# A change to a kernel

A Trainium2 kernel in raw Bass. Each change is traced through the code before it is run; then its result is given, and at the end why.

## The inputs

From the reference program:

~~~python
kernel_name = 'mk_adaln_d4_jaxref_r8_67c218'
~~~

The reference program's inputs, by name, type and shape:

~~~text
L0_attn_u: float32 [1, 2048, 128]
L0_attn_W_in: float32 [128, 2320]
L0_attn_conv_w: float32 [256, 4]
L0_attn_conv_b: float32 [256]
L0_attn_delta_param: float32 [16]
L0_attn_W_gate: float32 [128, 256]
L0_attn_norm_w: float32 [256]
L0_attn_W_out: float32 [256, 128]
L0_ffn_Wg: float32 [8, 128]
L0_ffn_W1: float32 [8, 512, 128]
L0_ffn_b1: float32 [8, 512]
L0_ffn_W2: float32 [8, 128, 512]
L0_ffn_b2: float32 [8, 128]
L0_c: float32 [1, 128]
L0_wmod: float32 [128, 768]
L1_attn_W_write: float32 [128, 128]
L1_attn_W_read: float32 [128, 128]
L1_attn_decay: float32 []
L1_attn_log_alpha: float32 []
L1_ffn_ln_g: float32 [128]
L1_ffn_ln_b: float32 [128]
L1_ffn_bn_g: float32 [128]
L1_ffn_bn_b: float32 [128]
L1_ffn_bn_mean: float32 [128]
L1_ffn_bn_var: float32 [128]
L1_ffn_Wr: float32 [128, 8]
L1_ffn_br: float32 [8]
L1_ffn_W_down: float32 [8, 128, 64]
L1_ffn_b_down: float32 [8, 64]
L1_ffn_W_up: float32 [8, 64, 128]
L1_ffn_b_up: float32 [8, 128]
L1_c: float32 [1, 128]
L1_wmod: float32 [128, 768]
L2_attn_Wq: float32 [8, 128, 128]
L2_attn_bq: float32 [8, 128]
L2_attn_Wk: float32 [8, 128, 128]
L2_attn_bk: float32 [8, 128]
L2_attn_Wv: float32 [8, 128, 128]
L2_attn_bv: float32 [8, 128]
L2_attn_Wo: float32 [8, 128, 128]
L2_attn_bo: float32 [8, 128]
L2_attn_ln1_s: float32 [8, 128]
L2_attn_ln1_b: float32 [8, 128]
L2_attn_Wf1: float32 [8, 128, 512]
L2_attn_bf1: float32 [8, 512]
L2_attn_Wf2: float32 [8, 512, 128]
L2_attn_bf2: float32 [8, 128]
L2_attn_ln2_s: float32 [8, 128]
L2_attn_ln2_b: float32 [8, 128]
L2_ffn_w_gate: float32 [352, 128]
L2_ffn_w_up: float32 [352, 128]
L2_ffn_w_down: float32 [128, 352]
L2_c: float32 [1, 128]
L2_wmod: float32 [128, 768]
L3_attn_W_in: float32 [128, 256]
L3_attn_W_xproj: float32 [128, 128]
L3_attn_W_dt: float32 [64, 128]
L3_attn_b_dt: float32 [128]
L3_attn_W_out: float32 [128, 128]
L3_attn_b_out: float32 [128]
L3_attn_W_res: float32 [128, 32]
L3_attn_A_log: float32 [16]
L3_ffn_gate_w: float32 [16, 128]
L3_ffn_gate_bias: float32 [16]
L3_ffn_Wg: float32 [16, 64, 128]
L3_ffn_Wu: float32 [16, 64, 128]
L3_ffn_Wd: float32 [16, 128, 64]
L3_ffn_Ws_g: float32 [128, 128]
L3_ffn_Ws_u: float32 [128, 128]
L3_ffn_Ws_d: float32 [128, 128]
L3_c: float32 [1, 128]
L3_wmod: float32 [128, 768]
~~~

## The kernel

This version passes the check below. Parts that the changes do not touch are left out, as marked.

~~~python
from contextlib import ExitStack
import numpy as np
import concourse.bass as bass
from concourse import mybir
P = 128
T = 2048
CH = 512
NCH = T // CH
NT = T // P
ALU = mybir.AluOpType
ACT = mybir.ActivationFunctionType
F32 = mybir.dt.float32
AX_X = mybir.AxisListType.X
AX_XY = mybir.AxisListType.XY
class Stage:
# ... lines 16 to 20 left out
    def __exit__(self, *exc):
        if exc[0] is None:
            self.zero_semaphores()
        return self.ctx.__exit__(*exc)
    def sb(self, name, *shape):
        return self.ctx.enter_context(self.nc.sbuf_tensor(f"{self.name}_{name}", list(shape), F32))
    def ps(self, name, *shape):
        return self.ctx.enter_context(self.nc.psum_tensor(f"{self.name}_{name}", list(shape), F32))
    def sem(self, name):
        s = self.ctx.enter_context(self.nc.semaphore(f"{self.name}_{name}"))
        self.sems.append(s)
        return s
    def zero_semaphores(self):
        for s in self.sems:
            self.nc.sync.sem_clear(s)
        self.nc.all_engine_barrier()
class Chain:
    def __init__(self, eng, sem):
        self.eng, self.sem, self.n = eng, sem, 0
    def link(self, ins):
        self.n += 1
        ins.then_inc(self.sem, 1)
        self.eng.wait_ge(self.sem, self.n)
def ch(j):
    return slice(j * CH, (j + 1) * CH)
def over(ap, n, axis=1):
    shape = list(ap.shape)
    return ap.unsqueeze(axis).broadcast_to(shape[:axis] + [n] + shape[axis:])
COLS = {"-1": -1.0, "1e-8": 1e-8, "1e-10": 1e-10, "ln_eps": 1e-5, "l2_eps": 1e-6, "rms_eps": 1.1920928955078125e-07,
        "one": 1.0}
def constant_parts():
    i = np.arange(P)
    row = lambda v: np.broadcast_to(np.asarray(v, np.float32), (P, len(v)))
# ... lines 54 to 61 left out
    lags = np.concatenate([np.maximum(i[None, :] - 1 - i[:, None], 0), np.broadcast_to(i, (P, P)),
                           (P - 1 - i)[:, None]], 1)
    return {
        "mean": np.full((P, P), 1.0 / P),
# ... lines 66 to 73 left out
        "eps32": row([1e-10] * 16 + [0.0] * 16),
        "h0": row(np.concatenate([0.01 * np.cos(phase), 0.01 * np.sin(phase)])),
        "cols": row(list(COLS.values())),
    }
class Constants:
    def __init__(self, tile):
        self.part, at = {}, 0
        for name, part in constant_parts().items():
            width = part.shape[1]
# ... lines 83 to 88 stand in the diff
    def col(self, name):
        k = list(COLS).index(name)
        return self.part["cols"][:, k:k + 1]
def load(nc, pairs, name):
    with Stage(nc, name) as st:
        loaded = st.sem("loaded")
        with nc.Block() as block:
            @block.sync
            def _(sp):
                for to, src in pairs[0::2]:
                    sp.dma_start(to, src).then_inc(loaded, 16)
                sp.wait_ge(loaded, 16 * len(pairs))
            @block.scalar
            def _(act):
                for to, src in pairs[1::2]:
                    act.dma_start(to, src).then_inc(loaded, 16)
def stage_modulation(nc, c, conds, wmods, mod):
    with Stage(nc, "mod") as st:
# ... lines 107 to 113 left out
        loaded, silu, done, step = st.sem("loaded"), st.sem("silu"), st.sem("done"), st.sem("step")
        with nc.Block() as block:
            @block.sync
            def _(sp):
                for layer in range(4):
                    sp.dma_start(cond[:, layer:layer + 1], conds[layer].rearrange("a d -> d a")).then_inc(loaded, 16)
                for layer in range(4):
                    sp.dma_start(w[:, layer], wmods[layer]).then_inc(loaded, 16)
            @block.scalar
            def _(act):
                act.wait_ge(loaded, 16 * 8)
                nc.scalar.activation(ex[:], cond[:], ACT.Exp, scale=-1.0).then_inc(silu, 1)
            @block.vector
            def _(dve):
# ... lines 128 to 130 left out
                chain.link(nc.vector.reciprocal(ex[:], ex[:]))
# ... lines 132 to 144 left out
            def _(pe):
                pe.wait_ge(silu, 2)
                for layer in range(4):
                    for k in range(6):
                        last = nc.tensor.matmul(ps[:, layer * 6 + k:layer * 6 + k + 1], w[:, layer, k * P:(k + 1) * P],
                                                act_c[:, layer:layer + 1], start=True, stop=True)
                last.then_inc(done, 1)
def stage_norm(nc, c, name, x, out, gain, shift, eps):
    with Stage(nc, name) as st:
        sq = st.sb("sq", P, T)
        var, root, r2, ve, rstd = [st.sb(n, P, NT) for n in "var root r2 ve rstd".split()]
        mean = [st.ps(f"mean{j}", P, CH) for j in range(NCH)]
        p_var = st.ps("p_var", P, NT)
        p_r = [st.ps(f"p_r{b}", P, CH) for b in range(3)]
        mean_done, centered, squared, var_done, var_read, log_done, root_done, step, rstd_done, spread, scaled = [
            st.sem(n) for n in ("mean_done centered squared var_done var_read log_done root_done step rstd_done "
                                "spread scaled").split()]
        with nc.Block() as block:
            @block.tensor
            def _(pe):
                for j in range(NCH):
                    nc.tensor.matmul(mean[j][:], c.mean, x[:, ch(j)], start=True, stop=True).then_inc(mean_done, 1)
                for t in range(NT):
                    if t % 4 == 0:
                        pe.wait_ge(squared, t // 4 + 1)
                    last = nc.tensor.matmul(p_var[:, t:t + 1], sq[:, t * P:(t + 1) * P], c.mean[:, 0:1], start=True, stop=True)
                last.then_inc(var_done, 1)
                pe.wait_ge(rstd_done, 1)
                for t in range(NT):
# ... lines 174 to 176 left out
                    last = nc.tensor.matmul(p_r[j % 3][:, (t % 4) * P:(t % 4 + 1) * P], rstd[:, t:t + 1].broadcast_to([P, P]),
# ... lines 178 to 181 left out
            def _(act):
                nc.scalar.preload_act_table_set("natural_log_exp_and_others")
                for j in range(NCH):
                    act.wait_ge(centered, j + 1)
                    nc.scalar.activation(sq[:, ch(j)], out[:, ch(j)], ACT.Square).then_inc(squared, 1)
                act.wait_ge(var_read, 1)
                nc.scalar.activation(root[:], var[:], ACT.Ln).then_inc(log_done, 1)
                act.wait_ge(log_done, 1)
                nc.scalar.activation(root[:], root[:], ACT.Exp, scale=-0.5).then_inc(root_done, 1)
            @block.vector
            def _(dve):
                chain = Chain(dve, step)
                for j in range(NCH):
                    dve.wait_ge(mean_done, j + 1)
                    nc.vector.tensor_tensor(out[:, ch(j)], x[:, ch(j)], mean[j][:], ALU.subtract).then_inc(centered, 1)
# ... lines 197 to 209 left out
DS = 64
DH = 16
def stage_conv(nc, c, h, w_x, conv_w, conv_b, xc):
    with Stage(nc, "conv") as st:
# ... lines 214 to 216 left out
        zeroed, projected, copied, step, summed = [st.sem(n) for n in "zeroed projected copied step summed".split()]
        with nc.Block() as block:
            @block.tensor
            def _(pe):
                for k in range(2):
                    for j in range(NCH):
                        nc.tensor.matmul(ps[k * NCH + j][:], w_x[:, k * P:(k + 1) * P], h[:, ch(j)],
                                         start=True, stop=True).then_inc(projected, 1)
# ... lines 225 to 255 left out
def stage_ssm(nc, c, x, h, xc, w_b, w_c, w_dt, w_gate, w_out, delta, gate):
    with Stage(nc, "ssm") as st:
# ... lines 258 to 278 left out
            def _(act):
                nc.scalar.preload_act_table_set("natural_log_exp_and_others")
            @block.vector
            def _(dve):
                nc.vector.memset(state[:], 0.0).then_inc(start, 1)
# ... lines 284 to 292 left out
        with nc.Fori(0, NT) as i:
# ... lines 294 to 359 left out
            with ExitStack() as banks, nc.Block() as block:
# ... lines 361 to 365 left out
                def _(pe):
# ... lines 367 to 374 left out
                    for q in range(4):
# ... lines 376 to 384 left out
                        for r in range(4):
                            hd = head_at(q, r)
                            rows = slice((hd % 2) * DS, (hd % 2 + 1) * DS)
# ... lines 388 to 485 left out
def layer0_mixer(nc, c, a, mod, x, h):
    m = mod[:, 0]
    stage_norm(nc, c, "n0a", x, h, m[:, 1:2], m[:, 0:1], 1e-5)
    with Stage(nc, "l0a") as st:
        w_in = st.sb("w_in", P, 2320)
# ... lines 491 to 504 left out
            def _(dve):
                for k in range(2):
                    nc.vector.tensor_scalar(w_out[:, k], w_out[:, k], norm_w[:, k:k + 1], None, ALU.mult)
# ... lines 508 to 525 left out
def flat(ap):
    return ap.rearrange("p a b -> p (a b)")
# ... lines 528 to 547 left out
            def _(act):
                act_program(act)
# ... lines 550 to 558 left out
def weights_top2(nc, st, c, logits, cw):
    code, hot1, hot2, left = [st.sb(k, P, NT, 8) for k in "code hot1 hot2 left".split()]
    m1, m2, place, e2, den = [st.sb(k, P, NT) for k in "m1 m2 place e2 den".split()]
# ... lines 562 to 579 left out
def stage_experts_gelu(nc, c, x, h, cwt, w1, b1, w2, b2, gate):
    E, K = 8, 4
    units = [(e, k) for e in range(E) for k in range(K)]
    with Stage(nc, "eg") as st:
# ... lines 584 to 589 left out
        with nc.Fori(0, NCH) as j:
            tok = bass.ds(j * CH, CH)
            with nc.Block() as block:
# ... lines 593 to 614 left out
                def _(act):
                    for u, (e, k) in enumerate(units):
                        act.wait_ge(hidden, u + 1)
                        if u >= 2:
                            act.wait_ge(scaled, u - 1)
                        nc.scalar.activation(act_out[u % 2][:], p_h[u % 3][:], ACT.Gelu,
                                             bias=b1[:, e, k:k + 1]).then_inc(activated, 1)
# ... lines 622 to 644 left out
    bias = st.bias
# ... lines 646 to 688 left out
        p_g, p_u = [[st.ps(f"p_{n}{b}", P, CH) for b in range(2)] for n in "gu"]
# ... lines 690 to 716 left out
                def _(act):
                    for u in range(U):
                        act.wait_ge(gates, u + 1)
                        if u >= 2:
                            act.wait_ge(gated, u - 1)
                        nc.scalar.activation(sg[u % 2][:], p_g[u % 2][:], ACT.Silu).then_inc(activated, 1)
# ... lines 723 to 757 left out
def layer3_experts(nc, c, a, mod, x, h):
    m = mod[:, 3]
    stage_norm(nc, c, "n3b", x, h, m[:, 4:5], m[:, 3:4], 1e-5)
    with Stage(nc, "l3f") as st:
# ... lines 762 to 764 left out
        bias = st.sb("bias", P, 16)
# ... lines 766 to 775 left out
def stage_memory(nc, c, x, hp, w_write, w_read, decay, log_alpha, gate):
    with Stage(nc, "mem") as st:
# ... lines 778 to 783 left out
        alpha, alpha_inv = st.sb("alpha", P, 1), st.sb("alpha_inv", P, 1)
        memory = st.sb("memory", P, P)
        rt, wt, wtok, v, vg, rg, sc, reads, tmp = [st.sb(n, P, P) for n in "rt wt wtok v vg rg sc reads tmp".split()]
# ... lines 787 to 790 left out
            def _(act):
                nc.scalar.activation(alpha[:], log_alpha, ACT.Sigmoid)
                nc.scalar.activation(alpha_inv[:], log_alpha, ACT.Sigmoid, scale=-1.0)
                nc.scalar.activation(powers[:, 0:1], decay, ACT.Sigmoid).then_inc(gamma_made, 1)
# ... lines 795 to 834 left out
                def _(act):
                    nc.scalar.activation(wt[:], hp[:, tok], ACT.Copy).then_inc(taken, 1)
                    act.wait_ge(projected, 2)
                    nc.scalar.activation(wtok[:], p_wt[:], ACT.Copy).then_inc(turned_read, 1)
                    act.wait_ge(read_done, 1)
                    nc.scalar.activation(reads[:], p_r[:], ACT.Copy).then_inc(reads_copied, 1)
# ... lines 841 to 952 left out
            def _(dve):
                nc.vector.memset(hp[:, 0:1], 0.0)
        stage_norm(nc, c, "n1a", x, hp[:, 1:T + 1], m[:, 1:2], m[:, 0:1], 1e-5)
        stage_memory(nc, c, x, hp, w_write[:], w_read[:], decay[:], log_alpha[:], m[:, 2:3])
def layer1_adapter(nc, c, a, mod, x, h):
    m = mod[:, 1]
    stage_norm(nc, c, "n1b", x, h, m[:, 4:5], m[:, 3:4], 1e-5)
    with Stage(nc, "l1f") as st:
# ... lines 961 to 964 left out
        pairs = [(tile[:], a[f"L1_ffn_{n}"].partition_broadcast(P) if n == "br" else a[f"L1_ffn_{n}"])
# ... lines 966 to 969 left out
FF = 4
BLOCK_COLS = {"Wq": 128, "Wk": 128, "Wv": 128, "Wo": 128, "Wf1": 512, "Wf2": 512, "bq": 1, "bk": 1, "bv": 1, "bo": 1,
              "ln1_s": 1, "ln1_b": 1, "bf1": 4, "bf2": 1, "ln2_s": 1, "ln2_b": 1}
def stage_linear_attention(nc, c, cur, w):
    with Stage(nc, "la") as st:
# ... lines 975 to 987 left out
        with nc.Block() as block:
            @block.tensor
            def _(pe):
                for j in range(NCH):
                    for n, (bank, name) in enumerate(((p_k, "Wk"), (p_q, "Wq"), (p_v, "Wv"))):
                        before, kind = divmod(3 * j + n - 8, 3)
# ... lines 994 to 1060 left out
def stage_feed_forward(nc, c, cur, w):
    units = [(j, k) for j in range(NCH) for k in range(FF)]
    with Stage(nc, "ff") as st:
# ... lines 1064 to 1068 left out
        with nc.Block() as block:
# ... lines 1070 to 1088 left out
            def _(act):
# ... lines 1090 to 1094 left out
                for u, (j, k) in enumerate(units):
# ... lines 1096 to 1098 left out
                    nc.scalar.activation(hid[u % 3][:], p_h[u % 3][:], ACT.Gelu_apprx_tanh,
                                         bias=w["bf1"][:, k:k + 1]).then_inc(activated, 1)
# ... lines 1101 to 1104 left out
            def _(dve):
                for j in range(NCH):
                    dve.wait_ge(out_done, j + 1)
                    dve.wait_ge(summed, FF * (j + 1))
                    nc.vector.tensor_tensor(cur[:, ch(j)], cur[:, ch(j)], out[j % 2][:], ALU.add).then_inc(added, 1)
# ... lines 1110 to 1112 left out
        def _(dve):
            for j in range(NCH):
                nc.vector.scalar_tensor_tensor(out=x[:, ch(j)], in0=y[:, ch(j)], scalar=gate, in1=x[:, ch(j)],
                                               op0=ALU.mult, op1=ALU.add)
# ... lines 1117 to 1153 left out
def stage_quantize_weights(nc, c, raw_gu, raw_d, wq_gu, wq_d):
    with Stage(nc, "qw") as st:
        N = 8 * P
        mag, q, pick, sign = [st.sb(n, P, N) for n in "mag q pick sign".split()]
        scale, inv = st.sb("scale", P, 64), st.sb("inv", P, 64)
# ... lines 1159 to 1162 left out
            def _(act):
                nc.scalar.activation(sign[0:IP, 0:N], raw_gu, ACT.Sign).then_inc(signed, 1)
                act.wait_ge(quantized, 1)
                nc.scalar.activation(sign[:, 0:INTER], raw_d, ACT.Sign).then_inc(signed, 1)
# ... lines 1167 to 1192 left out
def stage_fp4_mlp(nc, c, x, h, wq_gu, wq_d, gate):
    G = 4
    with Stage(nc, "fp4") as st:
        ht, mag, q, pick, sign = [st.sb(n, P, G * P) for n in "ht mag q pick sign".split()]
        scale, inv = st.sb("scale", P, 32), st.sb("inv", P, 32)
# ... lines 1198 to 1204 left out
        step, sliced, turned, copied, signed, quantized, q_turned, q_copied = [st.sem(n) for n in (
            "step sliced turned copied signed quantized q_turned q_copied").split()]
        proj_g, proj_u, silu_done, hid_made, hsigned, hquantized, h_turned, h_copied, out_done = [st.sem(n) for n in (
            "proj_g proj_u silu_done hid_made hsigned hquantized h_turned h_copied out_done").split()]
        with nc.Fori(0, NCH) as j:
            tok = bass.ds(j * CH, CH)
            with ExitStack() as banks, nc.Block() as block:
                p_t = banks.enter_context(nc.psum_tensor("fp4_p_t", [P, G, P], F32))
                p_q = banks.enter_context(nc.psum_tensor("fp4_p_q", [P, G, P], F32))
                p_g, p_u = [[banks.enter_context(nc.psum_tensor(f"fp4_p_{n}{b}", [P, CH], F32)) for b in range(2)]
                            for n in "gu"]
# ... lines 1216 to 1242 left out
                def _(dve):
# ... lines 1244 to 1249 left out
                    quantize(nc, chain, ht[:], mag[:], q[:], pick[:], scale[:], inv[:], sign[:], P, 32).then_inc(quantized, 1)
# ... lines 1251 to 1261 left out
            with ExitStack() as banks, nc.Block() as block:
# ... lines 1263 to 1284 left out
            st.zero_semaphores()
def layer2_fp4(nc, c, a, mod, x, h):
    m = mod[:, 2]
    stage_norm(nc, c, "n2b", x, h, m[:, 4:5], m[:, 3:4], 1e-5)
    with Stage(nc, "l2f") as st:
        raw_gu, raw_d = st.sb("raw_gu", IP, 8, P), st.sb("raw_d", P, INTER)
        wq_gu, wq_d = st.sb("wq_gu", P, 2 * INTER), st.sb("wq_d", IP, IK, P)
        load(nc, [(raw_gu[:, 0:4], a["L2_ffn_w_gate"].rearrange("(k p) n -> p k n", p=IP)),
                  (raw_gu[:, 4:8], a["L2_ffn_w_up"].rearrange("(k p) n -> p k n", p=IP)),
                  (raw_d[:], a["L2_ffn_w_down"])], "l2f_load")
        stage_quantize_weights(nc, c, raw_gu[:].rearrange("p k n -> p (k n)"), raw_d[:], wq_gu[:], wq_d[:])
# ... lines 1296 to 1325 stand in the diff
        rv, e2s = to_dve3[:, 0:SN], to_dve3[:, SN:2 * SN]
# ... lines 1327 to 1354 stand in the diff
        def times_c(b, k):
            return nc.vector.tensor_tensor(prod[:, quarter(k)], rows[b][:, quarter(k), 3, :],
# ... lines 1357 to 1363 stand in the diff
                load_rows(sp, 0, 0)
            @block.scalar
            def _(act):
                nc.scalar.preload_act_table_set("natural_log_exp_and_others")
                act.wait_ge(dt_a, 2)
                nc.scalar.activation(expo[:], expo[:], ACT.Exp).then_inc(alpha, 1)
                act.wait_ge(alpha, 1)
                for n in range(2):
                    for k in range(2):
                        make_am(0, n, k).then_inc(am_made, 1)
            @block.vector
            def _(dve):
                for k in range(2):
# ... lines 1377 to 1387 stand in the diff
                nc.vector.memset(rec[:], 1.01).then_inc(begun, 1)
# ... lines 1389 to 1560 stand in the diff
        low = [st.sb(f"low{b}", 64, CH) for b in range(2)]
        sp_in, sp_a = st.sb("sp_in", P, T), st.sb("sp_a", P, T)
        z, z2 = st.sb("z", P, T), st.sb("z2", P, T)
        rbc = st.sb("rbc", P, NT, 128)
        sq = st.sb("sq", P, NT, 32)
        n2 = st.sb("n2", P, NT, 16)
        zero = st.sb("zero", SC, 128)
        (projected, silu_done, low_done, low_copied, dt_done, in_ready, abs_ready, exp_done, rbc_done,
         rbc_read, step, n2_ready, ln_ready, rn_ready, zeroed, rows_ready, stored) = [st.sem(n) for n in (
             "projected silu_done low_done low_copied dt_done in_ready abs_ready exp_done rbc_done "
             "rbc_read step n2_ready ln_ready rn_ready zeroed rows_ready stored").split()]
        with ExitStack() as banks, nc.Block() as block:
            p_p = [banks.enter_context(nc.psum_tensor(f"ri_p{b}", [P, CH], F32)) for b in range(8)]
            @block.tensor
            def _(pe):
                for k in range(2):
                    for j in range(NCH):
                        nc.tensor.matmul(p_p[k * NCH + j][:], w_in[:, k * P:(k + 1) * P], h[:, ch(j)],
                                         start=True, stop=True).then_inc(projected, 1)
            @block.scalar
            def _(act):
                for k, to in enumerate((x_in, sz)):
                    for j in range(NCH):
                        act.wait_ge(projected, k * NCH + j + 1)
                        nc.scalar.activation(to[:, ch(j)], p_p[k * NCH + j][:], ACT.Silu)
        with ExitStack() as banks, nc.Block() as block:
# ... lines 1587 to 1607 left out
            def _(act):
# ... lines 1609 to 1614 left out
                for j in range(NCH):
                    act.wait_ge(abs_ready, j + 1)
                    nc.scalar.activation(sp_a[:, ch(j)], sp_a[:, ch(j)], ACT.Exp, scale=-1.0).then_inc(exp_done, 1)
                act.wait_ge(n2_ready, 1)
                nc.scalar.activation(n2[:], n2[:], ACT.Ln).then_inc(ln_ready, 1)
                act.wait_ge(ln_ready, 1)
                nc.scalar.activation(n2[:], n2[:], ACT.Exp, scale=-0.5).then_inc(rn_ready, 1)
            @block.vector
            def _(dve):
                chain = Chain(dve, step)
                nc.vector.memset(zero[:], 0.0).then_inc(zeroed, 1)
                nc.vector.memset(dt_sb[:, T:T + SC], 0.0)
                nc.vector.memset(dtx[:, T:T + SC], 0.0)
# ... lines 1628 to 1638 left out
                chain.link(nc.vector.tensor_tensor(res, res, over(c.eps32, NT), ALU.add))
# ... lines 1640 to 1644 left out
                chain.link(nc.vector.reciprocal(z[:], z[:]))
# ... lines 1646 to 1658 left out
                for k in range(2):
                    half = rbc[:, :, 16 * k:16 * k + 16]
# ... lines 1661 to 1663 left out
            def _(sp):
                rows = tab.rearrange("t k n -> t (k n)")
                sp.wait_ge(zeroed, 1)
                sp.dma_start(rows[T:T + SC, :], zero[:]).then_inc(stored, 16)
                sp.wait_ge(rows_ready, 2)
                sp.dma_start(rows[0:T, :].rearrange("(i p) n -> p i n", p=P), rbc[:]).then_inc(stored, 16)
                sp.wait_ge(stored, 32)
# ... lines 1671 to 1687 left out
            def _(pe):
                for j in range(NCH):
                    pe.wait_ge(gated, j + 1)
                    nc.tensor.matmul(p_o[j][:], w_out, yz[:, ch(j)], start=True, stop=True).then_inc(out_done, 1)
def layer3_resonance(nc, c, a, mod, x, h):
    m = mod[:, 3]
    stage_norm(nc, c, "n3a", x, h, m[:, 1:2], m[:, 0:1], 1e-5)
    with Stage(nc, "l3a") as st:
        w_in, w_rbc = st.sb("w_in", P, 2 * P), st.sb("w_rbc", P, 128)
# ... lines 1697 to 1702 left out
        dt_sb, dtx = st.sb("dt", P, T + SC), st.sb("dtx", P, T + SC)
        y = st.sb("y", P, SC + T)
        tab = nc.dram_tensor("recurrence_rows", [T + SC, 4, 32], F32, kind="Internal").ap()
# ... lines 1706 to 1711 left out
            def _(act):
                nc.scalar.activation(a_neg[:], a_neg[:], ACT.Exp).then_inc(a_exp, 1)
            @block.vector
            def _(dve):
                nc.vector.tensor_scalar(w_rbc[:, 64:80], w_rbc[:, 64:80], -1.0, None, ALU.mult)
                dve.wait_ge(a_exp, 1)
                nc.vector.tensor_scalar(a_neg[:], a_neg[:], -1.0, None, ALU.mult)
# ... lines 1719 to 1738 left out
            def _(sp):
                sp.dma_start(a["out"], x[:]).then_inc(stored, 16)
                sp.wait_ge(stored, 16)
# ... lines 1742 to 1798 left out
~~~

## The check

Each version is built for the chip and then run in the instruction-level simulator with its race detector on. The run must end, and the outputs must be finite and agree with the reference within bounds. A version can fail by a data race, a semaphore race, a deadlock, NaN or inf, wrong values, a read of memory that it has not written, or a refusal by the build. The simulator fills memory that was never written with NaN and refuses most reads of bytes that still belong to an earlier tile.

## Change 1, to the kernel above

~~~diff
--- before.py
+++ after.py
@@ -83,6 +83,7 @@
             self.part[name] = tile[:, at:at + width]
             at += width
         q = self.part
+        self.square = tile[:, 0:4 * P]
         self.mean, self.ident, self.upto, self.before, self.bits = (q[n] for n in "mean ident upto before bits".split())
         self.head, self.sel8 = q["head"], q["sel8"]
         self.sel_pair, self.rank, self.eps32, self.h0 = (q[n] for n in "sel_pair rank eps32 h0".split())
@@ -1296,30 +1297,29 @@
         stage_fp4_mlp(nc, c, x, h, wq_gu, wq_d, m[:, 5:6])
 SN = 16
 SC = 32
-NB = 8
+NCHUNK = T // SC
 AT_EXP = 13
-MADE_AHEAD = 8
+MADE_AHEAD = 10
+FILLERS = 3
 def stage_scan(nc, c, dt_sb, dtx, y_out, tab, a_neg):
     with Stage(nc, "scan") as st:
         rows = [st.sb(f"rows{b}", P, SC, 4, 32) for b in range(2)]
-        drive = [st.sb(f"drive{b}", P, SC, 2, 32, 2) for b in range(2)]
+        drive = [st.sb(f"drive{b}", P, SC, 2, 32) for b in range(2)]
         expo = st.sb("expo", P, SC, SN)
         am = [st.sb(f"am{b}", P, SC, 2, SN) for b in range(2)]
         hist = [st.sb(f"hist{b}", P, SC, 2, SN) for b in range(2)]
         prod = st.sb("prod", P, SC, 32)
         rec, t2, den = [st.sb(n, P, SN) for n in "rec t2 den".split()]
-        v, csq, xam, cdot, units, gsq, ug = [st.sb(n, P, 2, SN) for n in "v csq xam cdot units gsq ug".split()]
-        un, g = [st.sb(n, P, 2, SN, 2) for n in "un g".split()]
+        v, vsq, csq, xam, cdot, un, gu, g, ug = [st.sb(n, P, 2, SN) for n in "v vsq csq xam cdot un gu g ug".split()]
         eps64 = st.sb("eps64", P, 2, 32)
-        vm = st.sb("vm", P, 2, 2, SN)
-        dots = st.sb("dots", P, 2, 2, SN)
+        vm, dots, units = [st.sb(n, P, 2, 2, SN) for n in "vm dots units".split()]
         power = st.sb("power", P, 2, SN, 2)
-        pairs = st.sb("pairs", P, 64)
+        pairs = st.sb("pairs", P, 2, 64)
         carr = [st.ps(f"carr{b}", P, 512) for b in range(2)]
         to_act, to_act2, in_act, to_dve, to_dve2, to_dve3 = [
             st.ps(n, P, 512) for n in "to_act to_act2 in_act to_dve to_dve2 to_dve3".split()]
         c2, w, s_floor = to_act[:, 0:SN], to_act[:, 32:64], to_act[:, 64:96]
-        v2, g2 = to_act2[:, 0:SN], to_act2[:, SN:2 * SN]
+        v2, s_dir = to_act2[:, 0:SN], to_act2[:, 32:64]
         lm1, lm2, lv, lc, lg, lgd, smag = (in_act[:, k * SN:(k + 1) * SN] for k in range(7))
         zrc, mag = to_dve[:, 0:32], to_dve[:, 32:48]
         lmag, rg = to_dve2[:, 0:SN], to_dve2[:, SN:2 * SN]
@@ -1327,28 +1327,28 @@
         odd = lambda tile: tile.rearrange("p (n k) -> p n k", k=2)[:, :, 1]
         flat = lambda t: t[:].rearrange("p c n -> p (c n)")
         (rows_in, dt_a, alpha, am_made, drive_made, y_prod, y_sum, begun, h_ready, carrier, t2_ready, lm1_ready,
-         lv_ready, lm2_ready, rv_ready, lmag_ready, csq_ready, lc_ready, rc_ready, mag_ready, lg_ready, lgd_ready,
-         smag_ready, rg_ready, e2s_ready, v_ready, v2_ready, vm_ready, dots_ready, al_ready, xam_ready, c2_ready,
-         cdot_ready, units_ready, cross_ready, w_terms, w_ready, un_ready, p_ready, s_ready, g_ready, gsq_ready, g2_ready,
-         ug_ready, den_ready, rec_ready, mag_twice, zeroed) = [st.sem(n) for n in (
+         lm2_ready, lmag_ready, lv_ready, rv_ready, csq_ready, lc_ready, w_in, mag_ready, lg_ready, lgd_ready,
+         smag_ready, ug_in, e2s_ready, v_ready, vsq_ready, v2_ready, vm_ready, dots_ready, al_ready, xam_ready,
+         c2_ready, cdot_ready, w_ready, units_ready, un_ready, cross_ready, p_ready, s_ready, gu_ready, ug_ready,
+         den_ready, rec_ready, zeroed) = [st.sem(n) for n in (
              "rows_in dt_a alpha am_made drive_made y_prod y_sum begun h_ready carrier t2_ready lm1_ready "
-             "lv_ready lm2_ready rv_ready lmag_ready csq_ready lc_ready rc_ready mag_ready lg_ready lgd_ready "
-             "smag_ready rg_ready e2s_ready v_ready v2_ready vm_ready dots_ready al_ready xam_ready c2_ready "
-             "cdot_ready units_ready cross_ready w_terms w_ready un_ready p_ready s_ready g_ready gsq_ready g2_ready "
-             "ug_ready den_ready rec_ready mag_twice zeroed").split()]
+             "lm2_ready lmag_ready lv_ready rv_ready csq_ready lc_ready w_in mag_ready lg_ready lgd_ready "
+             "smag_ready ug_in e2s_ready v_ready vsq_ready v2_ready vm_ready dots_ready al_ready xam_ready "
+             "c2_ready cdot_ready w_ready units_ready un_ready cross_ready p_ready s_ready gu_ready ug_ready "
+             "den_ready rec_ready zeroed").split()]
         def load_rows(sp, t0, b):
-            sp.dma_start(rows[b][:], tab[bass.ds(t0, SC), :, :].partition_broadcast(P)).then_inc(rows_in, 16)
+            sp.dma_start(rows[b][:], tab[t0:t0 + SC, :, :].partition_broadcast(P)).then_inc(rows_in, 16)
         quarter = lambda k: slice(k * (SC // 4), (k + 1) * (SC // 4))
         half = lambda k: slice(k * (SC // 2), (k + 1) * (SC // 2))
         def dt_times_a(t0, k):
             n = SC // 2
             return nc.vector.tensor_tensor(
-                expo[:, half(k)], dt_sb[:, bass.ds(t0 + k * n, n)].unsqueeze(2).broadcast_to([P, n, SN]),
+                expo[:, half(k)], dt_sb[:, t0 + k * n:t0 + (k + 1) * n].unsqueeze(2).broadcast_to([P, n, SN]),
                 over(a_neg[:], n), ALU.mult)
         def make_drive(t0, b, r):
             return nc.vector.scalar_tensor_tensor(
-                out=drive[b][:, r].rearrange("p k n j -> p (k n) j")[:, :, 1], in0=rows[b][:, r, 1:3].rearrange("p k n -> p (k n)"),
-                scalar=dtx[:, bass.ds(t0 + r, 1)], in1=eps64[:].rearrange("p k n -> p (k n)"), op0=ALU.mult, op1=ALU.add)
+                out=drive[b][:, r].rearrange("p k n -> p (k n)"), in0=rows[b][:, r, 1:3].rearrange("p k n -> p (k n)"),
+                scalar=dtx[:, t0 + r:t0 + r + 1], in1=eps64[:].rearrange("p k n -> p (k n)"), op0=ALU.mult, op1=ALU.add)
         def make_am(b, n, k):
             scale, bias = ((-0.25, 1.25), (-1.0, 1.0))[n]
             return nc.scalar.activation(am[b][:, half(k), n], expo[:, half(k)], ACT.Copy, scale=scale, bias=bias)
@@ -1357,7 +1357,7 @@
                                            hist[b][:, quarter(k)].rearrange("p t c n -> p t (c n)"), ALU.mult)
         def sum_y(t0, k):
             q = SC // 4
-            return nc.vector.tensor_reduce(y_out[:, bass.ds(t0 + k * q, q)], prod[:, quarter(k)], AX_X, ALU.add)
+            return nc.vector.tensor_reduce(y_out[:, t0 + k * q:t0 + (k + 1) * q], prod[:, quarter(k)], AX_X, ALU.add)
         with nc.Block() as block:
             @block.sync
             def _(sp):
@@ -1377,11 +1377,8 @@
                     dt_times_a(0, k).then_inc(dt_a, 1)
                 nc.vector.memset(zrc, 0.0).then_inc(begun, 1)
                 nc.vector.memset(pairs[:], 0.0).then_inc(begun, 1)
-                nc.vector.memset(un[:], 0.0).then_inc(begun, 1)
-                for b in range(2):
-                    nc.vector.memset(drive[b][:], 0.0).then_inc(begun, 1)
                 nc.vector.memset(eps64[:], 0.0).then_inc(begun, 1)
-                dve.wait_ge(begun, 6)
+                dve.wait_ge(begun, 3)
                 nc.vector.tensor_copy(eps64[:, 0], c.eps32).then_inc(begun, 1)
                 nc.vector.tensor_copy(eps64[:, 1, SN:2 * SN], c.eps32[:, 0:SN]).then_inc(begun, 1)
                 nc.vector.memset(rows[1][:], 0.0).then_inc(begun, 1)
@@ -1389,172 +1386,161 @@
                 nc.vector.memset(hist[1][:], 0.0).then_inc(zeroed, 1)
                 dve.wait_ge(zeroed, 1)
                 nc.vector.tensor_copy(hist[1][:, SC - 1].rearrange("p c n -> p (c n)"), c.h0).then_inc(begun, 1)
-                dve.wait_ge(begun, 11)
+                dve.wait_ge(begun, 8)
                 dve.wait_ge(rows_in, 16)
                 for r in range(SC):
                     make_drive(0, 0, r).then_inc(drive_made, 1)
         st.zero_semaphores()
-        with nc.Fori(0, T // (NB * SC)) as i:
-            t_base = i * (NB * SC)
-            with nc.Block() as block:
-                @block.sync
-                def _(sp):
-                    for m in range(NB):
-                        sp.wait_ge(y_prod, 4 * m + 4)
-                        load_rows(sp, t_base + (m + 1) * SC, (m + 1) % 2)
-                    sp.wait_ge(rows_in, 16 * NB)
-                @block.tensor
-                def _(pe):
-                    for s in range(NB * SC):
-                        b, r = (s - 1) // SC % 2, (s - 1) % SC
-                        nc.tensor.matmul(carr[s % 2][:, 0:32], c.mean, c.eps32, start=True, stop=False)
-                        if s:
-                            pe.wait_ge(h_ready, s)
-                        nc.tensor.matmul(carr[s % 2][:, 0:32], c.mean, hist[b][:, r].rearrange("p c n -> p (c n)"),
-                                         start=False, stop=True).then_inc(carrier, 1)
-                @block.scalar
-                def _(act):
-                    for s in range(NB * SC):
-                        m, r = divmod(s, SC)
-                        if s:
-                            act.wait_ge(rec_ready, s)
-                        nc.scalar.activation(t2[:], rec[:], ACT.Square, bias=-1.0).then_inc(t2_ready, 1)
-                        act.wait_ge(t2_ready, s + 1)
-                        nc.scalar.activation(lm1, t2[:], ACT.Ln, bias=1e-8).then_inc(lm1_ready, 1)
-                        act.wait_ge(lm1_ready, s + 1)
-                        nc.scalar.activation(lm2, lm1, ACT.Exp, scale=0.5).then_inc(lm2_ready, 1)
-                        act.wait_ge(v2_ready, s + 1)
-                        nc.scalar.activation(lv, v2, ACT.Ln).then_inc(lv_ready, 1)
-                        act.wait_ge(lm2_ready, s + 1)
-                        nc.scalar.activation(lmag, lm2, ACT.Ln, bias=1e-8).then_inc(lmag_ready, 1)
-                        act.wait_ge(lv_ready, s + 1)
-                        nc.scalar.activation(rv, lv, ACT.Exp, scale=-0.5).then_inc(rv_ready, 1)
-                        act.wait_ge(carrier, s + 1)
-                        nc.scalar.activation(flat(csq), carr[s % 2][:, 0:32], ACT.Square).then_inc(csq_ready, 1)
-                        act.wait_ge(c2_ready, s + 1)
-                        nc.scalar.activation(lc, c2, ACT.Ln).then_inc(lc_ready, 1)
-                        act.wait_ge(lc_ready, s + 1)
-                        nc.scalar.activation(odd(zrc), lc, ACT.Exp, scale=-0.5).then_inc(rc_ready, 1)
-                        act.wait_ge(w_ready, s + 1)
-                        nc.scalar.activation(mag, odd(w), ACT.Exp).then_inc(mag_ready, 1)
-                        nc.scalar.activation(drive[m % 2][:, r, 0, :, 0].rearrange("p (c n) -> p c n", c=2),
-                                             over(odd(w), 2), ACT.Exp).then_inc(mag_twice, 1)
-                        if r in (AT_EXP, AT_EXP + 1):
-                            k = r - AT_EXP
-                            act.wait_ge(dt_a, 2 * m + k + 1)
-                            nc.scalar.activation(expo[:, half(k)], expo[:, half(k)], ACT.Exp).then_inc(alpha, 1)
-                        if AT_EXP + 2 <= r < AT_EXP + 6:
-                            n, k = divmod(r - AT_EXP - 2, 2)
-                            act.wait_ge(alpha, 2 * m + k + 1)
-                            make_am((m + 1) % 2, n, k).then_inc(am_made, 1)
-                        act.wait_ge(s_ready, s + 1)
-                        nc.scalar.activation(lg, odd(s_floor), ACT.Ln, bias=1e-8).then_inc(lg_ready, 1)
-                        act.wait_ge(lg_ready, s + 1)
-                        nc.scalar.activation(smag, lg, ACT.Exp, scale=0.5).then_inc(smag_ready, 1)
-                        act.wait_ge(smag_ready, s + 1)
-                        nc.scalar.activation(e2s, smag, ACT.Exp, scale=-2.0).then_inc(e2s_ready, 1)
-                        act.wait_ge(g2_ready, s + 1)
-                        nc.scalar.activation(lgd, g2, ACT.Ln, bias=1e-36).then_inc(lgd_ready, 1)
-                        act.wait_ge(lgd_ready, s + 1)
-                        nc.scalar.activation(rg, lgd, ACT.Exp, scale=-0.5).then_inc(rg_ready, 1)
-                @block.vector
-                def _(dve):
-                    pl_aml = power[:].rearrange("p j n k -> p j (n k)")
-                    for s in range(NB * SC):
-                        m, r = divmod(s, SC)
-                        b = m % 2
-                        h_in = hist[(s - 1) // SC % 2][:, (s - 1) % SC]
-                        if s and r == 0:
-                            dve.wait_ge(drive_made, SC * m)
-                            dve.wait_ge(am_made, 4 * m)
-                        if s:
-                            dve.wait_ge(h_ready, s)
-                        nc.vector.tensor_tensor(flat(v), h_in.rearrange("p c n -> p (c n)"), c.eps32,
-                                                ALU.add).then_inc(v_ready, 1)
-                        dve.wait_ge(t2_ready, s + 1)
-                        nc.vector.scalar_tensor_tensor(out=v2, in0=h_in[:, 0], scalar=2e-10, in1=t2[:],
-                                                       op0=ALU.mult, op1=ALU.add).then_inc(v2_ready, 1)
-                        dve.wait_ge(v_ready, s + 1)
-                        nc.vector.tensor_tensor(vm[:].rearrange("p k c n -> p k (c n)"), over(flat(v), 2),
-                                                drive[b][:, r, :, :, 1], ALU.mult).then_inc(vm_ready, 1)
-                        dve.wait_ge(vm_ready, s + 1)
-                        nc.vector.tensor_tensor(dots[:, 0], vm[:, :, 0], vm[:, :, 1], ALU.add).then_inc(dots_ready, 1)
-                        dve.wait_ge(lmag_ready, s + 1)
-                        nc.vector.tensor_tensor(power[:, :, :, 1], am[b][:, r], over(lmag, 2),
-                                                ALU.mult).then_inc(al_ready, 1)
-                        dve.wait_ge(al_ready, s + 1)
-                        nc.vector.tensor_tensor(xam[:], rows[b][:, r, 0, :].rearrange("p (c n) -> p c n", c=2),
-                                                over(power[:, 1, :, 1], 2), ALU.mult).then_inc(xam_ready, 1)
-                        dve.wait_ge(csq_ready, s + 1)
-                        nc.vector.tensor_tensor(c2, csq[:, 0], csq[:, 1], ALU.add).then_inc(c2_ready, 1)
-                        dve.wait_ge(xam_ready, s + 1)
-                        nc.vector.tensor_tensor(flat(cdot), carr[s % 2][:, 0:32], flat(xam),
-                                                ALU.mult).then_inc(cdot_ready, 1)
-                        dve.wait_ge(dots_ready, 2 * s + 1)
-                        nc.vector.scalar_tensor_tensor(out=dots[:, 1], in0=v[:], scalar=-1e-10, in1=dots[:, 0],
-                                                       op0=ALU.mult, op1=ALU.add).then_inc(dots_ready, 1)
-                        dve.wait_ge(cdot_ready, s + 1)
-                        nc.vector.tensor_tensor(power[:, 0, :, 0], cdot[:, 0], cdot[:, 1],
-                                                ALU.add).then_inc(w_terms, 1)
-                        dve.wait_ge(rv_ready, s + 1)
-                        dve.wait_ge(dots_ready, 2 * s + 2)
-                        nc.vector.tensor_tensor(units[:], dots[:, 1], over(rv, 2), ALU.mult).then_inc(units_ready, 1)
-                        dve.wait_ge(w_terms, s + 1)
-                        dve.wait_ge(rc_ready, s + 1)
-                        nc.vector.tensor_tensor_scan(w, zrc, pl_aml[:, 0], 0.0, ALU.mult, ALU.add).then_inc(w_ready, 1)
-                        nc.vector.tensor_tensor(un[:, :, :, 1], v[:], over(rv, 2), ALU.mult).then_inc(un_ready, 1)
-                        dve.wait_ge(units_ready, s + 1)
-                        nc.vector.tensor_tensor(odd(pairs[:, 32:64]), units[:, 1], units[:, 1],
-                                                ALU.mult).then_inc(cross_ready, 1)
-                        if MADE_AHEAD <= r:
-                            if r == MADE_AHEAD:
-                                dve.wait_ge(rows_in, 16 * m + 16)
-                            for q in range((r - MADE_AHEAD) * SC // (SC - MADE_AHEAD), (r + 1 - MADE_AHEAD) * SC // (SC - MADE_AHEAD)):
-                                make_drive(t_base + (m + 1) * SC, 1 - b, q).then_inc(drive_made, 1)
-                        dve.wait_ge(mag_ready, s + 1)
-                        twice = pairs[:, 1:63].rearrange("p (j r) -> p j r", j=2)[:, :, 0:31:2]
-                        nc.vector.tensor_tensor(twice, over(mag, 2), over(units[:, 0], 2), ALU.add).then_inc(p_ready, 1)
-                        dve.wait_ge(mag_twice, s + 1)
-                        dve.wait_ge(un_ready, s + 1)
-                        nc.vector.tensor_tensor_scan(g[:].rearrange("p c n j -> p (c n j)"), un[:].rearrange("p c n j -> p (c n j)"),
-                                                     drive[b][:, r, 0].rearrange("p n j -> p (n j)"), 0.0, ALU.mult,
-                                                     ALU.add).then_inc(g_ready, 1)
-                        dve.wait_ge(p_ready, s + 1)
-                        dve.wait_ge(cross_ready, s + 1)
-                        nc.vector.tensor_tensor_scan(s_floor, pairs[:, 0:32], pairs[:, 32:64], 0.0, ALU.mult,
-                                                     ALU.add).then_inc(s_ready, 1)
-                        dve.wait_ge(g_ready, s + 1)
-                        nc.vector.tensor_tensor(gsq[:], g[:, :, :, 1], g[:, :, :, 1], ALU.mult).then_inc(gsq_ready, 1)
-                        dve.wait_ge(gsq_ready, s + 1)
-                        nc.vector.tensor_tensor(g2, gsq[:, 0], gsq[:, 1], ALU.add).then_inc(g2_ready, 1)
-                        kind, k = divmod(r, 4)
-                        if kind == 0:
-                            times_c(1 - b, k).then_inc(y_prod, 1)
-                        if kind == 1:
-                            dve.wait_ge(y_prod, 4 * m + k + 1)
-                            sum_y(t_base + m * SC, k).then_inc(y_sum, 1)
+        with nc.Block() as block:
+            @block.sync
+            def _(sp):
+                for m in range(NCHUNK - 1):
+                    sp.wait_ge(y_prod, 4 * m + 4)
+                    load_rows(sp, (m + 1) * SC, (m + 1) % 2)
+                sp.wait_ge(rows_in, 16 * (NCHUNK - 1))
+            @block.tensor
+            def _(pe):
+                for s in range(T):
+                    b, r = (s - 1) // SC % 2, (s - 1) % SC
+                    nc.tensor.matmul(carr[s % 2][:, 0:32], c.mean, c.eps32, start=True, stop=False)
+                    if s:
+                        pe.wait_ge(h_ready, s)
+                    nc.tensor.matmul(carr[s % 2][:, 0:32], c.mean, hist[b][:, r].rearrange("p c n -> p (c n)"),
+                                     start=False, stop=True).then_inc(carrier, 1)
+            @block.scalar
+            def _(act):
+                for s in range(T):
+                    m, r = divmod(s, SC)
+                    if s:
+                        act.wait_ge(rec_ready, s)
+                    nc.scalar.activation(t2[:], rec[:], ACT.Square, bias=-1.0).then_inc(t2_ready, 1)
+                    act.wait_ge(t2_ready, s + 1)
+                    nc.scalar.activation(lm1, t2[:], ACT.Ln, bias=1e-8).then_inc(lm1_ready, 1)
+                    act.wait_ge(lm1_ready, s + 1)
+                    nc.scalar.activation(lm2, lm1, ACT.Exp, scale=0.5).then_inc(lm2_ready, 1)
+                    act.wait_ge(lm2_ready, s + 1)
+                    nc.scalar.activation(lmag, lm2, ACT.Ln, bias=1e-8).then_inc(lmag_ready, 1)
+                    act.wait_ge(carrier, s + 1)
+                    nc.scalar.activation(flat(csq), carr[s % 2][:, 0:32], ACT.Square).then_inc(csq_ready, 1)
+                    act.wait_ge(v2_ready, s + 1)
+                    nc.scalar.activation(lv, v2, ACT.Ln).then_inc(lv_ready, 1)
+                    act.wait_ge(c2_ready, s + 1)
+                    nc.scalar.activation(lc, c2, ACT.Ln).then_inc(lc_ready, 1)
+                    act.wait_ge(lv_ready, s + 1)
+                    nc.scalar.activation(rv, lv, ACT.Exp, scale=-0.5).then_inc(rv_ready, 1)
+                    act.wait_ge(lc_ready, s + 1)
+                    nc.scalar.activation(odd(zrc), lc, ACT.Exp, scale=-0.5).then_inc(w_in, 1)
+                    act.wait_ge(w_ready, s + 1)
+                    nc.scalar.activation(mag, odd(w), ACT.Exp).then_inc(mag_ready, 1)
+                    if r in (AT_EXP, AT_EXP + 1) and m + 1 < NCHUNK:
+                        k = r - AT_EXP
+                        act.wait_ge(dt_a, 2 * m + k + 1)
+                        nc.scalar.activation(expo[:, half(k)], expo[:, half(k)], ACT.Exp).then_inc(alpha, 1)
+                    if AT_EXP + 2 <= r < AT_EXP + 6 and m + 1 < NCHUNK:
+                        n, k = divmod(r - AT_EXP - 2, 2)
+                        act.wait_ge(alpha, 2 * m + k + 1)
+                        make_am((m + 1) % 2, n, k).then_inc(am_made, 1)
+                    act.wait_ge(s_ready, 2 * s + 1)
+                    nc.scalar.activation(lg, odd(s_floor), ACT.Ln, bias=1e-8).then_inc(lg_ready, 1)
+                    act.wait_ge(s_ready, 2 * s + 2)
+                    nc.scalar.activation(lgd, odd(s_dir), ACT.Ln, bias=1e-36).then_inc(lgd_ready, 1)
+                    act.wait_ge(lg_ready, s + 1)
+                    nc.scalar.activation(smag, lg, ACT.Exp, scale=0.5).then_inc(smag_ready, 1)
+                    act.wait_ge(lgd_ready, s + 1)
+                    nc.scalar.activation(rg, lgd, ACT.Exp, scale=-0.5).then_inc(ug_in, 1)
+                    act.wait_ge(smag_ready, s + 1)
+                    nc.scalar.activation(e2s, smag, ACT.Exp, scale=-2.0).then_inc(e2s_ready, 1)
+            @block.vector
+            def _(dve):
+                pl_aml = power[:].rearrange("p j n k -> p j (n k)")
+                flat4 = lambda t: t[:].rearrange("p k c n -> p (k c) n")
+                for s in range(T):
+                    m, r = divmod(s, SC)
+                    b = m % 2
+                    h_in = hist[(s - 1) // SC % 2][:, (s - 1) % SC]
+                    if s and r == 0:
+                        dve.wait_ge(drive_made, SC * m)
+                        dve.wait_ge(am_made, 4 * m)
+                    if s:
+                        dve.wait_ge(h_ready, s)
+                    nc.vector.tensor_tensor(flat(v), h_in.rearrange("p c n -> p (c n)"), c.eps32,
+                                            ALU.add).then_inc(v_ready, 1)
+                    dve.wait_ge(v_ready, s + 1)
+                    nc.vector.tensor_tensor(vsq[:], v[:], v[:], ALU.mult).then_inc(vsq_ready, 1)
+                    nc.vector.tensor_tensor(vm[:].rearrange("p k c n -> p k (c n)"), over(flat(v), 2),
+                                            drive[b][:, r], ALU.mult).then_inc(vm_ready, 1)
+                    dve.wait_ge(vsq_ready, s + 1)
+                    nc.vector.tensor_tensor(v2, vsq[:, 0], vsq[:, 1], ALU.add).then_inc(v2_ready, 1)
+                    dve.wait_ge(vm_ready, s + 1)
+                    nc.vector.tensor_tensor(dots[:, 1], vm[:, :, 0], vm[:, :, 1], ALU.add).then_inc(dots_ready, 1)
+                    dve.wait_ge(lmag_ready, s + 1)
+                    nc.vector.tensor_tensor(power[:, :, :, 1], am[b][:, r], over(lmag, 2),
+                                            ALU.mult).then_inc(al_ready, 1)
+                    dve.wait_ge(al_ready, s + 1)
+                    nc.vector.tensor_tensor(xam[:], rows[b][:, r, 0, :].rearrange("p (c n) -> p c n", c=2),
+                                            over(power[:, 1, :, 1], 2), ALU.mult).then_inc(xam_ready, 1)
+                    dve.wait_ge(csq_ready, s + 1)
+                    nc.vector.tensor_tensor(c2, csq[:, 0], csq[:, 1], ALU.add).then_inc(c2_ready, 1)
+                    dve.wait_ge(xam_ready, s + 1)
+                    nc.vector.tensor_tensor(flat(cdot), carr[s % 2][:, 0:32], flat(xam), ALU.mult).then_inc(cdot_ready, 1)
+                    dve.wait_ge(dots_ready, 2 * s + 1)
+                    nc.vector.scalar_tensor_tensor(out=dots[:, 0], in0=v[:], scalar=-1e-10, in1=dots[:, 1],
+                                                   op0=ALU.mult, op1=ALU.add).then_inc(dots_ready, 1)
+                    dve.wait_ge(cdot_ready, s + 1)
+                    nc.vector.tensor_tensor(power[:, 0, :, 0], cdot[:, 0], cdot[:, 1], ALU.add).then_inc(w_in, 1)
+                    dve.wait_ge(w_in, 2 * s + 2)
+                    nc.vector.tensor_tensor_scan(w, zrc, pl_aml[:, 0], 0.0, ALU.mult, ALU.add).then_inc(w_ready, 1)
+                    dve.wait_ge(rv_ready, s + 1)
+                    nc.vector.tensor_tensor(flat4(units), flat4(dots), over(rv, 4), ALU.mult).then_inc(units_ready, 1)
+                    nc.vector.tensor_tensor(un[:], v[:], over(rv, 2), ALU.mult).then_inc(un_ready, 1)
+                    dve.wait_ge(units_ready, s + 1)
+                    nc.vector.tensor_tensor(pairs[:, :, 33:64:2], units[:, :, 1], units[:, :, 1],
+                                            ALU.mult).then_inc(cross_ready, 1)
+                    dve.wait_ge(mag_ready, s + 1)
+                    for k in range(2):
+                        twice = pairs[:, k, 1:63].rearrange("p (j r) -> p j r", j=2)[:, :, 0:31:2]
+                        nc.vector.tensor_tensor(twice, over(mag, 2), over(units[:, k, 0], 2), ALU.add).then_inc(p_ready, 1)
+                    dve.wait_ge(p_ready, 2 * s + 1)
+                    nc.vector.tensor_tensor_scan(s_floor, pairs[:, 0, 0:32], pairs[:, 0, 32:64], 0.0, ALU.mult,
+                                                 ALU.add).then_inc(s_ready, 1)
+                    dve.wait_ge(p_ready, 2 * s + 2)
+                    nc.vector.tensor_tensor_scan(s_dir, pairs[:, 1, 0:32], pairs[:, 1, 32:64], 0.0, ALU.mult,
+                                                 ALU.add).then_inc(s_ready, 1)
+                    nc.vector.tensor_tensor(gu[:], un[:], over(mag, 2), ALU.mult).then_inc(gu_ready, 1)
+                    dve.wait_ge(gu_ready, s + 1)
+                    nc.vector.tensor_tensor(flat(g), flat(gu), drive[b][:, r, 0], ALU.add).then_inc(ug_in, 1)
+                    kind, k = divmod(r, 4)
+                    if kind == 0:
+                        times_c(1 - b, k).then_inc(y_prod, 1)
+                    if kind == 1:
+                        dve.wait_ge(y_prod, 4 * m + k + 1)
+                        sum_y(m * SC, k).then_inc(y_sum, 1)
+                    if m + 1 < NCHUNK:
                         if r in (8, 9):
                             if m:
                                 dve.wait_ge(am_made, 4 * m)
-                            dt_times_a(t_base + (m + 1) * SC, r - 8).then_inc(dt_a, 1)
-                        dve.wait_ge(e2s_ready, s + 1)
-                        nc.vector.tensor_scalar(den[:], e2s, 0.5, 0.5, ALU.mult, ALU.add).then_inc(den_ready, 1)
-                        dve.wait_ge(den_ready, s + 1)
-                        nc.vector.reciprocal(rec[:], den[:]).then_inc(rec_ready, 1)
-                        dve.wait_ge(rg_ready, s + 1)
-                        nc.vector.tensor_tensor(ug[:], g[:, :, :, 1], over(rg, 2), ALU.mult).then_inc(ug_ready, 1)
-                        dve.wait_ge(rec_ready, s + 1)
-                        dve.wait_ge(ug_ready, s + 1)
-                        nc.vector.scalar_tensor_tensor(out=hist[b][:, r], in0=over(rec[:], 2), scalar=-1.0, in1=ug[:],
-                                                       op0=ALU.add, op1=ALU.mult).then_inc(h_ready, 1)
-            st.zero_semaphores()
-        with nc.Block() as block:
-            @block.vector
-            def _(dve):
+                            dt_times_a((m + 1) * SC, r - 8).then_inc(dt_a, 1)
+                        if r >= MADE_AHEAD:
+                            if r == MADE_AHEAD:
+                                dve.wait_ge(rows_in, 16 * m + 16)
+                            first, last = ((q - MADE_AHEAD) * SC // (SC - MADE_AHEAD) for q in (r, r + 1))
+                            for q in range(first, last):
+                                make_drive((m + 1) * SC, 1 - b, q).then_inc(drive_made, 1)
+                    dve.wait_ge(e2s_ready, s + 1)
+                    nc.vector.tensor_scalar(den[:], e2s, 0.5, 0.5, ALU.mult, ALU.add).then_inc(den_ready, 1)
+                    dve.wait_ge(ug_in, 2 * s + 2)
+                    nc.vector.tensor_tensor(ug[:], g[:], over(rg, 2), ALU.mult).then_inc(ug_ready, 1)
+                    dve.wait_ge(den_ready, s + 1)
+                    nc.vector.reciprocal(rec[:], den[:]).then_inc(rec_ready, 1)
+                    dve.wait_ge(rec_ready, s + 1)
+                    nc.vector.scalar_tensor_tensor(out=hist[b][:, r], in0=over(rec[:], 2), scalar=-1.0, in1=ug[:],
+                                                   op0=ALU.add, op1=ALU.mult).then_inc(h_ready, 1)
                 for k in range(4):
+                    if k == 0:
+                        dve.wait_ge(h_ready, T)
                     times_c(1, k).then_inc(y_prod, 1)
                 for k in range(4):
-                    dve.wait_ge(y_prod, k + 1)
+                    dve.wait_ge(y_prod, 4 * NCHUNK + k + 1)
                     sum_y(T, k).then_inc(y_sum, 1)
 def stage_resonant_inputs(nc, c, h, w_in, w_rbc, w_lr, w_dt, b_dt, x_in, sz, dt_sb, dtx, tab):
     with Stage(nc, "ri") as st:
~~~

### Trace

1. The hunks in order.
   - `Constants` gains `self.square = tile[:, 0:4 * P]`, with no printed reader.
   - Constants: `NB` goes, `NCHUNK = 64` comes, `MADE_AHEAD` goes from 8 to 10, and `FILLERS` has no printed reader.
   - Tiles: `drive` loses its last axis. `un` and `g` become `[P,2,16]`. `units` becomes `[P,2,2,16]` and `pairs` `[P,2,64]`. `vsq` and `gu` are new. `g2` gives way to `s_dir = to_act2[:, 32:64]`.
   - Semaphores: `w_in` and `ug_in` are each raised by ACT and DVE. `vsq_ready` and `gu_ready` are new.
   - Helpers take Python slices instead of `bass.ds`.
   - Prologue: fewer memsets, and the `begun` waits become 3 and 8.
   - Main part: 8 trips of 256 steps become 2048 unrolled steps in one block, with the last `times_c` and `sum_y` inside it.

2. Prologue counts. The memsets of `zrc`, `pairs` and `eps64` give `begun` 3. The two copies give 5, `rows[1]` 6, `rec` 7 and the `hist[1]` copy 8. Both waits agree. The removed memsets covered the zero slots in `un` and `drive`. In the new layout `make_drive` writes all 64 elements of `drive[b][:, r]`, and `un` is written whole each step. `pairs[:]` is still zeroed over both halves. The semaphore name string and the tuple list the same 45 names in the same order.

3. Row loads. SP at m=0 waits for `y_prod` 4 and loads rows 32..63 into `rows[1]`. At m=62 it waits for 252 and loads 2016..2047 into `rows[1]`. Its final wait is 16·63 = 1008. DVE waits for `16 * m + 16` at r=10, so load m+1 is complete before `y_prod` can reach 4(m+1)+4. Two loads never share the count. `times_c(1 - b, k)` finishes reading the old buffer before its load. At m=0 it reads the zeroed `rows[1]` and the prepared `hist[1]`.

4. Work made ahead. For r=10 the range is 0..0, and for r=31 it ends at 22·32//22 = 32, so 32 drives are made per chunk. The wait `SC * m` asks 32 at m=1 and 2016 at m=63. `dt_a` gets two per chunk, `alpha` two and `am_made` four. At m=1, r=8 the wait `am_made` 4 protects `expo` from being overwritten under chunk 0's `make_am`. At m=63 everything is skipped on both engines by `m + 1 < NCHUNK`. The counts close.

5. Can `w_in` reach `2 * s + 2` by the wrong increments? At s=0 ACT adds one after `lc_ready` 1, and DVE adds one with `power[:, 0, :, 0]`. ACT's second addition needs `c2_ready` 2, and that DVE instruction lies after this wait. The value 2 therefore means one from each. At s=1000 it is 1001 from each, and at s=2047 the total is 4096. For `ug_in`, ACT's next addition needs `s_ready` 2s+3, which also comes after DVE's wait. Neither wait is ambiguous.

6. Waits that disappeared: `cross_ready`, `un_ready`, and `dots_ready` 2s+2. Does the first scan read `pairs[:, 0, 32:64]` before the cross terms land? The cross write is followed on DVE by both `twice` writes, then `wait_ge(p_ready, 2 * s + 1)`. The Trainium skill's VectorE page says the queue is strict FIFO, and that a semaphore or one intervening DVE operation removes the stale read. The waited operation is a later one, so cross is done. Likewise `un` precedes the waited `p_ready`. `dots[:, 0]` precedes the DVE `w_in` increment awaited at 2s+2. All three reads are covered by waits on later DVE instructions.

7. PSUM banks.
   - `to_act2`: ACT reads `v2` before `rv_ready`, for which DVE waits before it can write `s_dir`. ACT reads `s_dir` before `rg`, and `ug_in` then holds back the next `v2` write.
   - `to_act`: ACT's read of `c2` precedes its `w_in`, its read of `w` precedes `mag_ready`, and its read of `s_floor` precedes `e2s_ready`. Each following DVE write comes after one of those.
   - `to_dve2`: does ACT write the next `lmag` while DVE reads `rg`? `ug` is issued before `reciprocal`, and ACT waits for `rec_ready`. The bank is clear.
   - `to_dve`: `gu` reads `mag` before `ug_in`, and the next `zrc` write needs the next `c2_ready`.
   - `to_dve3`: `units` and `un` precede `s_ready`, hence `e2s`.
   - `carr`: DVE waits for `csq_ready` before `cdot`. PE returns to a bank two steps later, past an awaited `h_ready`.

8. Shapes and operands. `vm` is `[P,2,32]` against `drive[b][:, r]` `[P,2,32]`. `flat4(units)` and `over(rv, 4)` are `[P,4,16]`. `pairs[:, :, 33:64:2]` is `[P,2,16]`, as is `units[:, :, 1]`. Each new tensor_tensor has at most one PSUM input (`mag` or `rv`), which VectorE allows.

9. Values. `twice` fills odd 1..31 and even 32..62. The scan gives P at even places and P²+cross at odd ones. Slot 0 of `dots` is now the corrected one, and the corrected one feeds `s_floor`, as before. Slot 1 is raw, so `s_dir` is (mag+u·d)²+(u·d⊥)². That equals |g|² for the unit vector `un` and the pair in `drive`. `v2` is now |h+eps|², where the old formula approximated the same quantity from `t2`. With h=0 it is 1e-20, so its Ln is finite. The drift is rounding only, unless cancellation in g magnifies it.

10. Is there a cycle? ACT's order is lmag, csq, lv, lc, rv, zrc, mag, lg, lgd, smag, rg, e2s. DVE supplies v2 before it waits for lmag, c2 after csq, and w after zrc. It waits for rv after that, then produces both `s_ready` values, and only then waits for e2s. Each wait has its source earlier, so the steps progress.

11. Tail. The main chunks raise `y_prod` to 256, and the tail waits 257..260 match `4 * NCHUNK + k + 1`. The last chunk is in `hist[1]` and `rows[1]`, and `h_ready` T=2048 is awaited first. `sum_y(T, k)` ends at T+32, the width of `y`. Eight PSUM tiles remain, and the `drive` tiles halve. Counts now rise to 4096 without clearing, and the program is about eight times longer in text. The Trainium skill does not say that a semaphore stops below that.

12. No fault was found. The riskiest new access is the scan over `pairs` without `cross_ready`, closed by `dve.wait_ge(p_ready, 2 * s + 1)` on a later DVE write. The remaining doubt is the large unrolled program with its high counts, and the numeric effect of `s_dir`. The forecast is that the version passes.

Verdict before the run: it passes the check (chance of passing: 80 in 100).

### Result

The version passed the check.

## Why change 1 passed

A near version failed with a data race:

~~~text
RaceCondition: Single-core race (core 0)
READ(scan_g) without proper synchronization with prior op WRITE(scan_g) which is DVE instruction #2459, but this READ is only synchronized with DVE instructions through #2458.
Prior Instruction I-73037 : DVE TensorTensor wait:S[scan_gu_ready]>=1 out=[dt.float32@scan_g_set:[[32, 128], [1, 32]]] in=[dt.float32@scan_gu_set:[[32, 128], [1, 32]], dt.float32@scan_drive0_set:[[2048, 128], [1, 32]]] op=AluOpType.add  update:S[scan_g_ready]++1
[cut]
~~~

From that version to this one (the hunks that bear on the fault; one other is left out):

~~~diff
--- before.py
+++ after.py
@@ -1448,5 +1448,5 @@
                     nc.scalar.activation(smag, lg, ACT.Exp, scale=0.5).then_inc(smag_ready, 1)
                     act.wait_ge(lgd_ready, s + 1)
-                    nc.scalar.activation(rg, lgd, ACT.Exp, scale=-0.5).then_inc(rg_ready, 1)
+                    nc.scalar.activation(rg, lgd, ACT.Exp, scale=-0.5).then_inc(ug_in, 1)
                     act.wait_ge(smag_ready, s + 1)
                     nc.scalar.activation(e2s, smag, ACT.Exp, scale=-2.0).then_inc(e2s_ready, 1)
@@ -1509,5 +1509,5 @@
                     nc.vector.tensor_tensor(gu[:], un[:], over(mag, 2), ALU.mult).then_inc(gu_ready, 1)
                     dve.wait_ge(gu_ready, s + 1)
-                    nc.vector.tensor_tensor(flat(g), flat(gu), drive[b][:, r, 0], ALU.add).then_inc(g_ready, 1)
+                    nc.vector.tensor_tensor(flat(g), flat(gu), drive[b][:, r, 0], ALU.add).then_inc(ug_in, 1)
                     kind, k = divmod(r, 4)
                     if kind == 0:
@@ -1529,5 +1529,5 @@
                     dve.wait_ge(e2s_ready, s + 1)
                     nc.vector.tensor_scalar(den[:], e2s, 0.5, 0.5, ALU.mult, ALU.add).then_inc(den_ready, 1)
-                    dve.wait_ge(rg_ready, s + 1)
+                    dve.wait_ge(ug_in, 2 * s + 2)
                     nc.vector.tensor_tensor(ug[:], g[:], over(rg, 2), ALU.mult).then_inc(ug_ready, 1)
                     dve.wait_ge(den_ready, s + 1)
~~~

The easiest place to break was the read of `g` by `ug`. The producer, `nc.vector.tensor_tensor(flat(g), flat(gu), drive[b][:, r, 0], ALU.add)`, is on the same DVE queue. In the near version it incremented `g_ready`, which the printed code before `ug` never awaited. `rg_ready` came from ACT and covered only `rg`. The message shows the result at a write gated by `scan_gu_ready>=1`, the first step: the READ of `scan_g` is ordered only through DVE #2458, while the add is #2459. The rule, from the message, is that for a compute instruction on DVE being earlier on the queue does not count as completed. The VectorE skill page also says the DRAIN does not make a same-engine read-after-write safe. It adds that one intervening DVE operation removes the stale read, and `den` intervenes here, so the checker is stricter than that observation; chip not run.

Now ACT's `rg` and DVE's `g` both increment `ug_in`, and `dve.wait_ge(ug_in, 2 * s + 2)` needs both. At s=0 the value 2 cannot be two ACT increments, because ACT's second `rg` waits on `s_ready` values that DVE produces after this wait.

`ug` itself needs no wait on `ug_ready`: `reciprocal` is issued after it, and `rec_ready` is awaited before the `hist` write. The same pattern covers `pairs`, `un` and `dots`.

The trace in hindsight. The forecast was right. Step 5 decided it: `ug_in` totals one from each engine per step, 2s+2, and cannot be met by two from one. It never said that this is what orders the read of `g`. Step 6 says the "VectorE page says the queue is strict FIFO"; that page states the semaphore and intervening-operation remedy, while strict FIFO is stated on the PSUM and TensorE pages. Its list "`cross_ready`, `un_ready`, and `dots_ready` 2s+2" is incomplete: the wait on `ug_ready` also went, closed by `rec_ready`. The other counts recompute correctly. The pass settles Step 12's doubts about values and counts to 4096 for the simulator only.

To carry over. When a wait on a same-engine producer is dropped and no explicit drain or barrier stands between, name for each later read the awaited increment that the producer or a later compute instruction on that engine makes; where one wait on a semaphore shared by two engines has to cover both, show that the awaited total cannot be reached without one increment from each.
